# A change to a kernel

A Trainium2 kernel in raw Bass. Each change is traced through the code before it is run; then its result is given, and at the end why.

## The inputs

From the reference program:

~~~python
kernel_name = 'mk_macaron_d1_jaxref_r4_77af8a'
~~~

The reference program's inputs, by name, type and shape:

~~~text
L0_attn_hidden_states: float32 [8, 512, 256]
L0_attn_Wq: float32 [256, 256]
L0_attn_bq: float32 [256]
L0_attn_Wk: float32 [256, 256]
L0_attn_bk: float32 [256]
L0_attn_Wv: float32 [256, 256]
L0_attn_bv: float32 [256]
L0_attn_Wo: float32 [256, 256]
L0_attn_bo: float32 [256]
L0_attn_pos_bias: float32 [16, 128, 128]
L0_ffn_macro_w: float32 [256, 4]
L0_ffn_micro_w: float32 [4, 256, 2]
L0_ffn_gate_w: float32 [8, 256, 512]
L0_ffn_up_w: float32 [8, 256, 512]
L0_ffn_down_w: float32 [8, 512, 256]
~~~

## The kernel

This version passes the check below. Parts that the changes do not touch are left out, as marked.

~~~python
import concourse.bass as bass
from concourse import mybir
from contextlib import ExitStack
F32 = mybir.dt.float32
I32 = mybir.dt.int32
F16 = mybir.dt.float16
ALU = mybir.AluOpType
ACT = mybir.ActivationFunctionType
AX = mybir.AxisListType
P = 128
B, S, D = 8, 512, 256
T = B * S
NT = T // P
TB = S // P
DC = D // P
F = 512
FC = F // P
G, E = 4, 2
NEXP = G * E
NS = NT + G - 1
NR = G + NEXP
# ... lines 22 to 25 left out
W, STRIDE = 128, 64
# ... lines 27 to 33 left out
HS = 2 * HD
NB = 4
# ... lines 36 to 62 left out
def macaron_kernel(nc, x_in, Wq, bq, Wk, bk, Wv, bv, Wo, bo, pos_bias, macro_w, micro_w, gate_w, up_w, down_w, out):
    ctx = ExitStack()
    with ctx:
        def sb(name, shape, dt=F32):
            return ctx.enter_context(nc.sbuf_tensor(name, shape, dt))
        def sem(name):
            return ctx.enter_context(nc.semaphore(name))
# ... lines 70 to 86 left out
        ident = sb("ident", [P, P])
# ... lines 88 to 97 left out
        wr = sb("wr", [P, DC, NR])
        stage = sb("stage", [P, TB, RW])
        stage_i = stage[:].bitcast(I32)
        def rows_in(r, v):
            return v[:, bass.ds(r * TB, TB), :] if type(r) is not int else v[:, r * TB:(r + 1) * TB, :]
# ... lines 103 to 107 left out
        ex = sb("ex", [P, TB, NR])
        sg = sb("sg", [P, TB, NR])
# ... lines 110 to 122 left out
        place = sb("place", [P, TB, G])
# ... lines 124 to 135 left out
        sl = sb("sl", [P, E, F])
# ... lines 137 to 166 left out
        bv_t, bv_s = part(DC), part(DC, P)
        xb = part(TB, D)
        sbias = part(NB, HQ, W)
        prob = w_all[:, NMAT * CH:(NMAT + AHEAD) * CH].rearrange("p (u h k) -> p u h k", u=NB, h=HQ)
        qs1 = sb("qs1", [P, NPAIR * S // 2])
        qs = tuple(v.bitcast(F16).rearrange("p (a s) -> p a s", a=NPAIR)
                   for v in (part(NPAIR * S // 2), qs1[:]))
        kt = h16[:].rearrange("p e l f -> p (e l f)").rearrange("p (l c s) -> p l c s", l=2, c=DC)
        qt = hb[:].rearrange("p e f -> p (e f)").bitcast(F16).rearrange("p (l c s) -> p l c s", l=2, c=DC)
        va = (part(NWIN, H, HS), sb("va1", [P, NWIN, H, HS])[:])
        pt_s = part(2, HQ * W)
        nmax = part(NB, HQ)
        rsum = part(2, H)
        rinv = part(H)
        rexp = part(H, HD)
        vsum = part(DC * W)
        qkb = sb("qkb", [P, 3, DC])
        inv_count = part(NWIN)
        ct = part(2, DC, W)
        wo_s, bo_s = part(DC, D), part(D)
        assert NGU * CH >= at[0] and at[0] - DC * D - D >= NGU * CH * (G - 1) // G
        ctxt = (sb("ctxt0", [P, DC, S]), sb("ctxt1", [P, DC, S]))
        x16 = ctxt[1][:].rearrange("p c s -> p (c s)").bitcast(F16)[:, 0:2 * D].rearrange("p (l d) -> p l d", l=2)
        xt = ctxt[0][:].rearrange("p c s -> p (c s)").bitcast(F16)[:, 0:2 * 2 * D].rearrange("p (b l c t) -> p b l c t", b=2, l=2, c=DC)
# ... lines 191 to 196 stand in the diff
        norm_step, var_ready, rstd_ready = sem("norm_step"), sem("var_ready"), sem("rstd_ready")
        xa_ready, xnt_psum, xnt_ready = sem("xa_ready"), sem("xnt_psum"), sem("xnt_ready")
        logits_done, ex_ready, route_step = sem("logits_done"), sem("ex_ready"), sem("route_step")
        oh_ready, rank_done, pos_ready = sem("oh_ready"), sem("rank_done"), sem("pos_ready")
        scattered = [sem("scattered1"), sem("scattered2")]
        totals_done, table_step, tables_ready, pads_written = (sem("totals_done"), sem("table_step"),
                                                                 sem("tables_ready"), sem("pads_written"))
        pad_ready = sem("pad_ready")
        xs_loaded, xn_ready, x_high, x_split, x_turned = (sem("xs_loaded"), sem("xn_ready"), sem("x_high"), sem("x_split"),
                                                          sem("x_turned"))
        ew_ready = sem("ew_ready")
        wmax_found, wmax_turned, wmax_diag, wmax_spread = (sem("wmax_found"), sem("wmax_turned"), sem("wmax_diag"),
                                                           sem("wmax_spread"))
        scale_step, scales_ready, w_high, w_low, w_saved = (sem("scale_step"), sem("scales_ready"), sem("w_high"),
                                                            sem("w_low"), sem("w_saved"))
        gu_done, silu_done, h_ready = sem("gu_done"), sem("silu_done"), sem("h_ready")
        h_high, h_split = sem("h_high"), sem("h_split")
        h_turned = [sem("h_turned0"), sem("h_turned1")]
        turn_open = sem("turn_open")
        d_done, y_ready, y_scattered, y_free = sem("d_done"), sem("y_ready"), sem("y_scattered"), sem("y_free")
        aw_loaded, apads_made, nbias_ready, icount_made = (
            sem("aw_loaded"), sem("apads_made"), sem("nbias_ready"), sem("icount_made"))
        xb_loaded, res_loaded = sem("xb_loaded"), sem("res_loaded")
        proj_done, k_ready, q_ready, v_ready = sem("proj_done"), sem("k_ready"), sem("q_ready"), sem("v_ready")
        k_high, q_high, km_loaded, qs_loaded = sem("k_high"), sem("q_high"), sem("km_loaded"), sem("qs_loaded")
        qk_loaded, ratio_ready, root_ready, qk_step, qk_scaled = (sem("qk_loaded"), sem("ratio_ready"), sem("root_ready"),
                                                                  sem("qk_step"), sem("qk_scaled"))
        s_done, sb_ready, p_ready = sem("s_done"), sem("sb_ready"), sem("p_ready")
        pt_psum, pt_ready, pv_done = sem("pt_psum"), sem("pt_ready"), sem("pv_done")
        rinv_ready, rexp_ready, rb_done, vsum_ready, ct_ready = (
            sem("rinv_ready"), sem("rexp_ready"), sem("rb_done"), sem("vsum_ready"), sem("ct_ready"))
        va_shifted, res_biased = sem("va_shifted"), sem("res_biased")
        km_zero = sem("km_zero")
        k_out, q_out, bv_ready, bo_done, bo_ready = sem("k_out"), sem("q_out"), sem("bv_ready"), sem("bo_done"), sem("bo_ready")
        stats_ready, p_norm_step, p_route_step = sem("stats_ready"), sem("p_norm_step"), sem("p_route_step")
# ... lines 232 to 237 stand in the diff
            return b * 2 + (B - 2) if type(b) is not int or b > 1 else B + b
        def route_use(b):
            return b * 2 + (B + 3) if type(b) is not int or b < B - 2 else 2 * B + b
        def head(u, h):
            q = u % NQ
            return 8 * (q // 2) + q % 2 + 2 * h
        def by_pairs(v, m, a):
            return v.rearrange("p (a m b e i) -> p m a e b i", a=2, m=DC, b=2, e=2)[:, m, a]
        def in_pairs(v, m, a):
            return v[:, m * P:(m + 1) * P].rearrange("p (a e b i) -> p a e b i", a=2, e=2, b=2)[:, a]
        def bc(v, axis, shape):
            return v.unsqueeze(axis).to_broadcast(shape)
        class Chain:
            def __init__(self, eng, name, start):
                self.eng, self.name, self.start, self.n = eng, name, start, 0
            def __call__(self, ins):
                self.n += 1
                ins.then_inc(self.name, 1)
                self.eng.wait_ge(self.name, self.start + self.n)
        def flat(v):
            return v.rearrange("p a d -> p (a d)")
        PREP_AT = dict(stats0=-5, stats1=-4, norm=-4, norm0=-2, norm1=-1, turn_prep0=1, copy_prep0=1, turn_prep1=2,
                       copy_prep1=2, k0a=3, k0b=4, high_k0=4, low_k0=5, k1a=5, k1b=6, high_k1=6, low_k1=7, q0a=7, q0b=8,
                       high_q0=8, low_q0=9, q1a=9, q1b=10, high_q1=10, low_q1=11, v0=15, copy_v0=15, v1=16, copy_v1=16,
                       v2=17, copy_v2=17, v3=18, copy_v3=18)
        PREP_FIRST = dict(stats0=0, stats1=0, norm=0, norm0=2, norm1=3, turn_prep0=4, copy_prep0=4, turn_prep1=5, copy_prep1=5,
                          k0a=6, k0b=7, high_k0=7, low_k0=8, k1a=8, k1b=9, high_k1=9, low_k1=10, q0a=10, q0b=11, high_q0=11,
                          low_q0=12, q1a=12, q1b=13, high_q1=13, low_q1=14, v0=15, copy_v0=15, v1=16, copy_v1=16, v2=17,
# ... lines 266 to 277 stand in the diff
                for name, u in (ROUTE_LAST if owner == B - 1 else ROUTE_AT).items():
                    SIDE[owner * UNITS + u].append((name, owner))
            if owner < B - 1:
                for name, u in (PREP_AT if owner else PREP_FIRST).items():
                    SIDE[owner * UNITS + u].append((name, owner))
        def steps(unit):
            return SIDE[unit] if unit >= 0 else ()
        def ahead(b, u, last):
            if u + 2 < UNITS:
                return b, u + 2
            return None if last else (b + 1, u + 2 - UNITS)
        def all_batches(batch):
            for b in range(B):
                batch(b, b % 2, b == 0, b == B - 1)
        def tile_loop(eng, step, first_=1, end=NS // 2 - 1):
            with eng.Fori(first_, end) as i:
                for par in range(2):
                    step(i * 2 + par, par)
        def which(k):
            return 2 if k >= NGU else k % 2
        def beside(r):
            of = LOOK if r in LOOK else SPLIT
            n = NMAT // len(of)
            k = of.index(r) * n
            return range(k, k + n // 3), range(k + n // 3, k + n)
        block = ctx.enter_context(nc.Block())
        @block.sync
        def _(sp):
            def load_x(r, par):
                sp.dma_start(rows_in(r, tiles)[:, :, 0:D], x_in[bass.ds(r, 1)].rearrange("a (t p) d -> p (a t) d", p=P)
                             if type(r) is not int else x_in[r].rearrange("(t p) d -> p t d", p=P)).then_inc(x_loaded[par], 16)
            load_x(0, 0)
            load_x(1, 1)
            sp.dma_start(wr[:, :, 0:G], macro_w.rearrange("(c p) g -> p c g", p=P)).then_inc(wr_loaded, 16)
            for g in range(G):
                sp.dma_start(wr[:, :, G + E * g:G + E * g + E],
# ... lines 314 to 318 left out
            for e in range(NEXP):
                for k, w, chunks in ((2 * e, gate_w, DC), (2 * e + 1, up_w, DC), (NGU + e, down_w, FC)):
                    sp.dma_start(w32(k).rearrange("p (c n) -> p c n", c=chunks),
# ... lines 322 to 334 left out
            def ffn(n):
# ... lines 336 to 344 left out
                def load(j):
                    at_ = tile_start[0:1, bass.ds(j, 1)] if type(j) is not int else tile_start[0:1, j:j + 1]
                    row = sp.value_load(at_, min_val=0, max_val=SPARE)
                    dst = tiles[:, j, :] if type(j) is int else flat(tiles[:, bass.ds(j, 1), :])
# ... lines 349 to 353 left out
                def turn_x(j, par):
                    sp.wait_ge(x_split, j + (t0 + 1))
                    sp.sem_inc(turn_open, 1)
                    if type(j) is not int or t0 + j >= 2:
# ... lines 358 to 361 left out
                def turn_h(j, par, e):
                    sp.wait_ge(h_split, j * E + (t0 * E + e + 1))
                    sp.sem_inc(turn_open, 1)
                    if type(j) is not int or t0 + j >= 2:
# ... lines 366 to 372 left out
                def step(j, par, saving=False):
                    turn_h(j, par, 0)
                    if type(j) is not int or j + LOADS_AHEAD < NS:
                        load_after(j + LOADS_AHEAD)
                    if type(j) is not int or j + 2 < NS:
                        turn_x(j + 2, par)
                    turn_h(j, par, 1)
                    if saving:
                        save(j - 2)
# ... lines 382 to 398 left out
            def rows_of(b):
                if type(b) is int:
# ... lines 401 to 469 left out
        def _(pool):
            for v, c in ((ident, 0.0), (tri, 1.0), (ones, 1.0), (mhalf, -0.5), (pads, 0.0), (seen, 0.0)):
# ... lines 472 to 481 left out
            pool.affine_select(out=ident[:], in_=ident[:], compare_op=ALU.not_equal, fill=1.0, base=0,
# ... lines 483 to 597 left out
            def find_place(a, step):
                pool.wait_ge(placed, a + 1 + OPEN)
                step(pool.tensor_tensor(place[:], place[:], oh[:], ALU.mult))
                step(pool.tensor_tensor(halves[:], place[:, :, 0:G // 2], place[:, :, G // 2:G], ALU.add))
# ... lines 602 to 607 left out
            def side(s, b, par):
# ... lines 609 to 614 left out
                if s == "r_norm":
                    tok = token_no[:, bass.ds((b - 1) * TB, TB)] if type(b) is not int else token_no[:, (b - 1) * TB:b * TB]
                    norm(route_use(b - 1), stage[:, :, C_MEAN], stage[:, :, C_RSTD])
                    pool.tensor_copy(stage_i[:, :, C_TOK], tok).then_inc(tok_put, 1)
                if s == "choose0":
                    held[0] = choose(b - 1)
                if s in ("choose0", "choose1"):
                    held[1] = next(held[0])
                if s == "place":
# ... lines 624 to 626 left out
            def scatter_rows(b):
                pool.wait_ge(tok_put, b)
                scatter(b + (B - 1), route_use(b - 1), stage, B, scattered[1])
# ... lines 630 to 647 left out
                        side(s, owner, owner % 2)
            pool.tensor_tensor(minus_one[:], mhalf[:], mhalf[:], ALU.add).then_inc(minus_made, 1)
            pool.memset(topk_eps[:], TOPK_EPS).then_inc(minus_made, 1)
            pool.wait_ge(minus_made, 2)
            all_batches(batch)
            expand(B - 1, 1, NWIN - 1)
            accumulate(B - 1, 1, NWIN - 2)
            accumulate(B - 1, 1, NWIN - 1)
            scatter_rows(B - 1)
            power(route_use(B - 1), ln_t[:, 5, :], ln_t[:, 4, :], B + 1)
            scatter(2 * B - 1, route_use(B - 1), stage, B, scattered[1])
            ffn(1, out)
        @block.scalar
        def _(act):
            def high(k):
                if k >= AHEAD:
                    act.wait_ge(w_low, k - AHEAD + 1)
                i = which(k)
                nc.scalar.activation(w_part(k, 0), w32(k), ACT.Copy, scale=w_scale[:, i:i + 1]).then_inc(w_high, 1)
            def copy_xnt(k, dst=xnt, chunks=range(DC)):
                for c in chunks:
                    act.wait_ge(xnt_psum, k * DC + (c + 1 + OPEN))
                    nc.scalar.copy(dst[:, c, :], bank[6 + c][:]).then_inc(xnt_ready, 1)
            def exp_logits(r, lg):
# ... lines 672 to 677 stand in the diff
                    act.wait_ge(gu_done, j * E + (t0 * E + e + 1))
                    if not first_:
                        act.wait_ge(h_ready, j * E + (t0 * E + e - 1))
                    nc.scalar.activation(sl[:, e], bank[2 * e][:], ACT.Silu, scale=back[:, 0:1]).then_inc(silu_done, 1)
                def high_x(j):
                    act.wait_ge(xn_ready, j + (t0 + 1))
                    if type(j) is not int or t0 + j:
                        act.wait_ge(x_turned, j * 16 + t0 * 16)
                    nc.scalar.activation(x16[:, 0], xn[:], ACT.Copy, scale=X_SCALE).then_inc(x_high, 1)
                def high_h(j, e):
                    act.wait_ge(h_ready, j * E + (t0 * E + e + 1))
                    if type(j) is not int or t0 + j:
                        act.wait_ge(h_turned[e], j * 16 + t0 * 16)
                    nc.scalar.copy(h16[:, e, 0], hb[:, e]).then_inc(h_high, 1)
                def step(j, par):
                    silu(j, 0, type(j) is int and j == 0)
                    high_h(j, 0)
                    if type(j) is not int or j + 2 < NS:
                        high_x(j + 2)
                    silu(j, 1, type(j) is int and j == 0)
                    high_h(j, 1)
                nc.scalar.preload_act_table(ACT.Silu)
                high_x(0)
                high_x(1)
# ... lines 702 to 706 left out
            nc.scalar.preload_act_table(ACT.Exp)
            copy_xnt(0)
            with act.Fori(0, SPLIT[0]) as r:
                exp_logits(r, bank[2])
                copy_xnt(r + 1)
            act.wait_ge(scales_ready, 1)
            for r in SPLIT:
# ... lines 714 to 716 left out
                exp_logits(r, bank[2])
# ... lines 718 to 722 left out
            nc.scalar.preload_act_table(ACT.Exp)
            act.wait_ge(qk_scaled, 2)
            def high_k(b, m):
                act.wait_ge(proj_done, b * NPROJ + (m + 1))
                if m == 0 and (type(b) is not int or b):
                    act.wait_ge(km_loaded, b * (16 * K_COPIES))
                nc.scalar.activation(kt[:, 0, m, :], bank[6 + m][:], ACT.Identity, bias=qkb[:, 1, m:m + 1]).then_inc(k_high, 1)
            def high_q(b, m):
                act.wait_ge(proj_done, b * NPROJ + (DC + m + 1))
                if m == 0 and (type(b) is not int or b):
                    act.wait_ge(qs_loaded, b * (16 * Q_COPIES))
                nc.scalar.activation(qt[:, 0, m, :], bank[6 + m][:], ACT.Identity, bias=qkb[:, 2, m:m + 1]).then_inc(q_high, 1)
            def copy_v(b, par, t):
                def pairs(v):
                    return v.rearrange("p (a e i) -> p a e i", e=2, i=HD)
                act.wait_ge(proj_done, b * NPROJ + (2 * DC + t + 1))
                dst = va[par][:, 2 * t].rearrange("p (a b) (f i) -> p a (b f) i", b=2, i=HD)[:, :, 0:4:3, :]
                nc.scalar.copy(dst, pairs(bank[6 + t % 2][:, 0:D])).then_inc(v_ready, 1)
            def copy_values(b, par, n):
                act.wait_ge(pv_done, b * UNITS + (n + 1) * NQ)
                if n or type(b) is not int or b:
                    act.wait_ge(ct_ready, b * NWIN + n)
                nc.scalar.copy(vsum, bank[4 + (par + n) % 2][:, 0:DC * W]).then_inc(vsum_ready, 1)
            def side(s, b, par):
                first_, last = b == 0, b == B - 1
                if s in ("copy_route0", "copy_route1"):
                    copy_xnt(route_use(b - 1), xnt_r, (int(s[-1]),))
# ... lines 750 to 756 stand in the diff
                    high_k(b + 1, int(s[-1]))
                if s in ("high_q0", "high_q1"):
                    high_q(b + 1, int(s[-1]))
            def batch(b, par, first_, last):
                for u in range(UNITS):
                    n, q = divmod(u, NQ)
                    act.wait_ge(sb_ready, b * UNITS + (u + 1))
                    if u >= NB or not first_:
                        act.wait_ge(pt_psum, b * UNITS + (u - NB + 1))
                    for h in range(HQ):
                        a = nc.scalar.activation(prob[:, u % NB, h], sbias[:, u % NB, h], ACT.Exp,
                                                 bias=nmax[:, u % NB, h:h + 1], scale=-1.0,
                                                 accum_out=rsum[:, (par + n) % 2, head(u, h):head(u, h) + 1])
                    a.then_inc(p_ready, 1)
                    if q == 2:
                        if n:
                            copy_values(b, par, n - 1)
                        elif not first_:
                            copy_values(b - 1, 1 - par, NWIN - 1)
                    for s, owner in steps(b * UNITS + u - 2):
                        side(s, owner, owner % 2)
            copy_xnt(prep_use(0))
            high_k(0, 0)
            high_k(0, 1)
            high_q(0, 0)
            high_q(0, 1)
            act.wait_ge(q_ready, DC)
            for l in range(2):
                act.dma_start(spread[1, l].rearrange("q r n -> (q r) n"), qt[:, l].rearrange("p c s -> p (c s)")).then_inc(q_out, 16)
            act.wait_ge(apads_made, 2)
            for t in range(TB):
                copy_v(0, 0, t)
            act.wait_ge(q_out, 32)
            for t, part_ in enumerate((0, 0, 1)):
                r = 2 * HD * t
                act.dma_start(qs[0][r:r + 2 * HD].rearrange("p (q m) s -> p q (m s)", q=NQ), spread[1, part_].rearrange("q r n -> r q n")).then_inc(qs_loaded, 16)
# ... lines 793 to 799 stand in the diff
            for s in (xnt_psum, s_done, o_done):
                pe.sem_inc(s, OPEN)
            def transpose(dst, src):
                return nc.tensor.transpose(dst, src, ident[:])
            def turn_batch(k, chunks=range(DC)):
                pe.wait_ge(xa_ready, k * TB + TB)
                for c in chunks:
                    for t in range(TB):
                        tr = transpose(bank[6 + c][:, t * P:(t + 1) * P], xa[:, t, c * P:(c + 1) * P])
                    tr.then_inc(xnt_psum, 1)
            def logits(r, k, lg, src=xnt, tiles_of=range(TB)):
                pe.wait_ge(xnt_ready, k * DC + DC)
                for t in tiles_of:
                    for c in range(DC):
                        mm = nc.tensor.matmul(lg[:, t * NR:(t + 1) * NR], src[:, c, t * P:(t + 1) * P], wr[:, c, :],
# ... lines 815 to 820 stand in the diff
                nc.tensor.matmul(rk[:, 0:TB * G], ones[:], seen[:, 0:TB].rearrange("p t g -> p (t g)"),
                                 start=False, stop=True).then_inc(rank_done, 1)
            def ffn(n, tot):
                t0 = n * NS
                nc.tensor.matmul(tot[:, 0:G], ones[:], seen[:, TB], start=True, stop=True).then_inc(totals_done, 1)
                def parts(chunks):
                    return [(hl, hr, c) for hl, hr in ((0, 0), (0, 1), (1, 0)) for c in range(chunks)]
                def gate_up(j, par, g, e):
                    pe.wait_ge(x_turned, j * 16 + (t0 + 1) * 16)
                    if type(j) is not int or j:
                        pe.wait_ge(h_ready, j * E + (t0 * E + e - 1))
                    for w in range(2):
                        for i, (hx, hw, c) in enumerate(parts(DC)):
                            mm = nc.tensor.matmul(bank[2 * e + w][:], xt[:, par, hx, c, :],
                                                  flat(gu16[:, bass.ds(g * E + e, 1), w, hw, c, :]),
                                                  start=(i == 0), stop=(i == 3 * DC - 1))
                    mm.then_inc(gu_done, 1)
                def down(j, par, g, e):
                    pe.wait_ge(h_turned[e], j * 16 + (t0 + 1) * 16)
                    if e == 0:
                        pe.wait_ge(y_ready, j + t0 + OPEN)
                    for i, (hh, hw, f) in enumerate(parts(FC)):
                        mm = nc.tensor.matmul(bank[6][:, 0:D], htt[:, par, e, hh, f, :],
                                              flat(d16[:, bass.ds(g * E + e, 1), hw, f, :]),
                                              start=(e == 0 and i == 0), stop=(e == E - 1 and i == 3 * FC - 1))
                    mm.then_inc(d_done, 1)
                def group(j):
                    at_ = tile_group[0:1, j:j + 1] if type(j) is int else tile_group[0:1, bass.ds(j, 1)]
# ... lines 849 to 853 left out
                def step(j, par):
                    ga = group(j)
                    behind = type(j) is not int or j >= 2
                    gb = group(j - 2) if behind else None
                    gate_up(j, par, ga, 0)
                    if behind:
                        down(j - 2, par, gb, 0)
                    gate_up(j, par, ga, 1)
                    if behind:
                        down(j - 2, par, gb, 1)
# ... lines 864 to 875 left out
            with pe.Fori(0, SPLIT[0]) as r:
                logits(r, r, bank[2])
                turn_batch(r + 1)
                rank(r, bank[3])
            pe.wait_ge(wmax_found, 1)
            nc.tensor.transpose(bank[4][0:NSPAN, 0:P], wm[:], ident[:]).then_inc(wmax_turned, 1)
            pe.wait_ge(wmax_diag, 1)
            nc.tensor.matmul(bank[5][:, 0:NSPAN], ones[0:NSPAN, :], wmt[:, 1:NSPAN + 1], start=True, stop=True).then_inc(wmax_spread, 1)
            with pe.Fori(SPLIT[0], B - 1) as r:
                logits(r, r, bank[2])
                turn_batch(r + 1)
                rank(r, bank[3])
            logits(B - 1, B - 1, bank[2])
            rank(B - 1, bank[3])
            ffn(0, bank[2])
            pe.wait_ge(qk_scaled, 2)
            def project(m, w, chunks=range(DC)):
                for c in chunks:
                    mm = nc.tensor.matmul(bank[6 + m][:], w[:, c, m * P:(m + 1) * P], xnt[:, c, :],
                                          start=(c == 0), stop=(c == DC - 1))
                if c == DC - 1:
                    mm.then_inc(proj_done, 1)
            def project_v(t, ready):
                pe.wait_ge(*ready)
                for c in range(DC):
                    mm = nc.tensor.matmul(bank[6 + t % 2][:, 0:D], xnt[:, c, t * P:(t + 1) * P], wv_s[:, c, :],
                                          start=(c == 0), stop=(c == DC - 1))
                mm.then_inc(proj_done, 1)
            def project_out(b, par, t, ready=None):
# ... lines 905 to 910 left out
                for c in range(DC):
                    mm = nc.tensor.matmul(bank[6 + t % 2][:, 0:D], ctxt[par][:, c, t * P:(t + 1) * P], wo_s[:, c, :],
                                          start=(c == 0), stop=(c == DC - 1))
                mm.then_inc(o_done, 1)
            def scores(b, par, u, early):
# ... lines 916 to 921 left out
                for m in range(DC):
                    mm = nc.tensor.matmul(bank[u % 2][:, 2 * m * W:2 * (m + 1) * W].rearrange("p (h k) -> p h k", h=2),
# ... lines 924 to 926 left out
                mm.then_inc(s_done, 1)
            def turn(b, u, early):
# ... lines 929 to 931 left out
                for h in range(HQ):
                    tr = transpose(bank[2 + u % 2][:, h * W:(h + 1) * W], prob[:, u % NB, h])
                tr.then_inc(pt_psum, 1)
            def values(b, par, u, first_):
# ... lines 936 to 943 left out
                for h in range(HQ):
                    m, odd = divmod(q, 2)
                    mm = nc.tensor.matmul(bank[4 + (par + n) % 2][HS * h:HS * (h + 1), m * W:(m + 1) * W],
                                          va[par][:, n, head(u, h), :], pt_s[:, u % 2, h * W:(h + 1) * W],
                                          start=(odd == 0), stop=(odd == 1))
                mm.then_inc(pv_done, 1)
            def factors(b, par, n):
                pe.wait_ge(rexp_ready, b * NWIN + (n + 1))
                pe.wait_ge(vsum_ready, b * NWIN + (n + 1))
                for m in range(DC):
                    mm = nc.tensor.matmul(bank[4 + (par + n) % 2][:, (DC + m) * W:(DC + m + 1) * W],
                                          rexp[:, m * HC:(m + 1) * HC, :].rearrange("p h i -> p (h i)"), ident[:],
                                          start=True, stop=True)
                mm.then_inc(rb_done, 1)
            def side(s, b, par):
# ... lines 959 to 964 left out
                if s in ("k0a", "k0b", "k1a", "k1b"):
                    c = "ab".index(s[2])
                    pe.wait_ge(xnt_ready, prep_use(b + 1) * DC + (c + 1))
                    project(int(s[1]), wk_s, (c,))
                if s in ("q0a", "q0b", "q1a", "q1b"):
                    m, c = int(s[1]), "ab".index(s[2])
                    pe.wait_ge(k_ready, b * DC + (DC + m + 1))
                    project(m, wq_s, (c,))
                if s in ("v0", "v1", "v2", "v3"):
                    t = int(s[1])
                    if t >= 2:
                        project_v(t, (v_ready, b * TB + (TB + t - 1)))
                    elif first_:
                        project_v(t, (q_ready, b * DC + (DC + t + 1)))
                    else:
                        project_v(t, (res_ready, b * TB + (t - 1 + OPEN)))
                if s in ("o0", "o1", "o2", "o3"):
                    t = int(s[1])
                    if t >= 2:
                        project_out(b - 1, 1 - par, t)
                    elif last:
                        project_out(b - 1, 1 - par, t, ((xnt_ready, route_use(b - 2) * DC + DC), (placed, b - 1 + OPEN))[t])
                    else:
                        project_out(b - 1, 1 - par, t, (q_ready, b * DC + (DC + t + 1)))
                if s in ("turn_route0", "turn_route1"):
                    pe.wait_ge(res_ready, b * TB + OPEN)
# ... lines 991 to 998 stand in the diff
                for u in range(UNITS):
                    if ahead(b, u, last):
                        b2, u2 = ahead(b, u, last)
                        scores(b2, par if u2 > u else 1 - par, u2, False)
                    turn(b, u, first_ and u < 2)
                    if u:
                        values(b, par, u - 1, first_)
                    elif not first_:
                        values(b - 1, 1 - par, UNITS - 1, False)
                    if u % NQ == 3:
                        if u > NQ:
                            factors(b, par, u // NQ - 1)
                        elif not first_:
                            factors(b - 1, 1 - par, NWIN - 1)
                    for s, owner in steps(b * UNITS + u):
                        side(s, owner, owner % 2)
            turn_batch(prep_use(0))
            pe.wait_ge(xnt_ready, prep_use(0) * DC + DC)
            for m in range(DC):
                project(m, wk_s)
            for m in range(DC):
                pe.wait_ge(k_ready, m + 1)
                project(m, wq_s)
            pe.wait_ge(aw_loaded, 16 * ATTN_LOADS)
            pe.wait_ge(apads_made, 2)
            pe.wait_ge(bv_ready, 1)
            for c in range(DC):
                mm = nc.tensor.matmul(bank[5][:, 0:D], bv_s[:, c, :], wo_s[:, c, :], start=(c == 0), stop=(c == DC - 1))
            mm.then_inc(bo_done, 1)
            for t in range(TB):
                project_v(t, (q_ready, t + 1) if t < 2 else (v_ready, t - 1))
            pe.wait_ge(v_ready, TB)
            pe.wait_ge(bo_ready, 1)
            scores(0, 0, 0, True)
            scores(0, 0, 1, True)
            all_batches(batch)
            values(B - 1, 1, UNITS - 1, False)
            factors(B - 1, 1, NWIN - 1)
            for t in range(TB):
# ... lines 1038 to 1044 stand in the diff
        def _(dve):
            for s in (y_ready, res_ready, placed):
                dve.sem_inc(s, OPEN)
            def whole(parts):
                said = None
                for said in parts:
                    pass
                return said
            def norm_stats(k, src, mean, i=None):
                step = Chain(dve, norm_step, k * NORM_STEPS)
                for t in range(0 if i else TB):
                    if t == TB // 2:
                        yield
                    i = nc.vector.bn_stats(stats[:, t, :], src[:, t, 0:D])
                step(i)
                s, d, v, dd, _, var = (ln_t[:, n, :] for n in range(6))
                nc.vector.tensor_tensor(s, stats[:, :, 1], stats[:, :, 4], ALU.add)
                nc.vector.tensor_tensor(d, stats[:, :, 1], stats[:, :, 4], ALU.subtract)
                step(nc.vector.tensor_tensor(v, stats[:, :, 2], stats[:, :, 5], ALU.add))
                nc.vector.tensor_scalar(mean, s, 0.5, None, ALU.mult)
                nc.vector.scalar_tensor_tensor(out=dd, in0=d, scalar=0.25, in1=d, op0=ALU.mult, op1=ALU.mult)
                step(nc.vector.tensor_scalar(v, v, 1.0 / D, LN_EPS, ALU.mult, ALU.add))
                assert step.n == NORM_STEPS
                nc.vector.tensor_tensor(var, v, dd, ALU.add).then_inc(var_ready, 1)
            def normalise(k, src, mean, rstd, half=None):
                dve.wait_ge(rstd_ready, k + 1)
                dve.wait_ge(xnt_psum, k * DC + OPEN)
                for t in range(TB) if half is None else range(half * TB // 2, (half + 1) * TB // 2):
                    nc.vector.tensor_scalar(xa[:, t, :], src[:, t, 0:D], mean[:, t:t + 1], rstd[:, t:t + 1],
# ... lines 1074 to 1082 stand in the diff
                yield
                step(nc.vector.tensor_tensor(eqw[:], eq[:], bc(gweight[:], 1, [P, TB, G]), ALU.mult))
                step(nc.vector.tensor_reduce(first[:], eqw[:], AX.X, ALU.max))
                nc.vector.tensor_tensor(oh[:], eqw[:], bc(first[:], 2, [P, TB, G]), ALU.is_equal).then_inc(oh_made, 1)
                assert step.n == PICK_STEPS
            def tile_stats(k, src, t):
                if t == 0:
                    dve.wait_ge(rstd_ready, k)
                i = nc.vector.bn_stats(stats[:, t, :], src[:, t, 0:D])
                if t == TB - 1:
                    i.then_inc(stats_ready, 1)
            def stats_route(k, st, st_i, tile0):
                tok = token_no[:, bass.ds(tile0, TB)] if type(tile0) is not int else token_no[:, tile0:tile0 + TB]
                nc.vector.tensor_copy(st_i[:, :, C_TOK], tok)
                yield from norm_stats(k, st, st[:, :, C_MEAN])
            def norm_route(k, st, half=None):
# ... lines 1099 to 1106 stand in the diff
                yield step
                step(nc.vector.tensor_tensor(eqw[:], eq[:], bc(gweight[:], 1, [P, TB, G]), ALU.mult))
                step(nc.vector.tensor_reduce(first[:], eqw[:], AX.X, ALU.max))
                nc.vector.tensor_tensor(oh[:], eqw[:], bc(first[:], 2, [P, TB, G]), ALU.is_equal)
                step(nc.vector.tensor_copy(seen[:, 0], seen[:, TB]))
                for t in range(TB):
                    i = nc.vector.tensor_tensor(seen[:, t + 1], seen[:, t], oh[:, t], ALU.add)
                    if t < TB - 1:
                        step(i)
                i.then_inc(oh_ready, 1)
                yield step
                step(nc.vector.tensor_tensor(picked[:], sg[:, :, G:].rearrange("p t (g e) -> p t g e", g=G),
                                             bc(oh[:], 3, [P, TB, G, E]), ALU.mult))
                step(nc.vector.tensor_reduce(u01[:], picked[:].rearrange("p t g e -> p t e g"), AX.X, ALU.add))
                s, d, den, rc = (rs4[:, n, :] for n in range(4))
                nc.vector.tensor_scalar(d, best[:], TOPK_EPS, None, ALU.add)
                step(nc.vector.tensor_tensor(s, u01[:, :, 0], u01[:, :, 1], ALU.add))
                yield step
                step(nc.vector.scalar_tensor_tensor(out=den, in0=s, scalar=TOPK_EPS, in1=d, op0=ALU.add, op1=ALU.mult))
                step(nc.vector.reciprocal(rc, den))
                step(nc.vector.tensor_tensor(s, best[:], rc, ALU.mult))
                step(nc.vector.tensor_tensor(rows[:, :, C_W:C_W + E], u01[:], bc(s, 2, [P, TB, E]), ALU.mult))
                yield step
            def find_place(r, place_no, rk, step):
                dve.wait_ge(rank_done, r + 1)
                step(nc.vector.tensor_tensor(place[:], rk[:, 0:TB * G].rearrange("p (t g) -> p t g", g=G),
                                             bc(gcap[:], 1, [P, TB, G]), ALU.add))
                step(nc.vector.tensor_tensor(place[:], place[:], oh[:], ALU.mult))
                step(nc.vector.tensor_reduce(posf[:], place[:], AX.X, ALU.add))
                assert step.n == ROUTE_STEPS - 1, step.n
                dst = pos[:, place_no] if type(place_no) is int else flat(pos[:, bass.ds(place_no, 1)])
# ... lines 1138 to 1171 left out
            def ffn(n):
                t0 = n * NS
                def of_tile(v, j, lo, hi):
                    if type(j) is int:
                        return v[:, j, lo:hi]
                    return flat(v[:, bass.ds(j, 1), lo:hi])
                def norm_tile(j):
                    dve.wait_ge(xs_loaded, (j + (t0 + 1)) * 16)
                    if type(j) is not int or t0 + j:
# ... lines 1181 to 1187 left out
                def product(j, e):
                    dve.wait_ge(silu_done, j * E + (t0 * E + e + 1))
                    if type(j) is not int or t0 + j:
# ... lines 1191 to 1193 left out
                    nc.vector.scalar_tensor_tensor(out=hb[:, e], in0=bank[2 * e + 1][:], scalar=ew[:, e:e + 1],
                                                   in1=sl[:, e], op0=ALU.mult, op1=ALU.mult).then_inc(h_ready, 1)
                def expert_weights(j):
                    if type(j) is not int or j:
# ... lines 1198 to 1209 left out
                def step(j, par):
                    known = type(j) is int
                    product(j, 0)
                    if not known or j + 2 < NS:
                        norm_tile(j + 2)
                    low_h(j, 0)
                    if not known or j + 2 < NS:
                        low_x(j + 2)
                    product(j, 1)
                    if not known or j + 1 < NS:
                        expert_weights(j + 1)
                    if not known or j >= 2:
                        finish(j - 2)
                    low_h(j, 1)
# ... lines 1224 to 1241 left out
            def scales():
# ... lines 1243 to 1253 left out
                nc.vector.tensor_scalar(wmt[:, 1:NSPAN + 1], ident[0:NSPAN, 0:NSPAN], wmt[:, 0:1], None, ALU.mult).then_inc(wmax_diag, 1)
# ... lines 1255 to 1272 left out
            def route(r, x_count, between=None):
# ... lines 1274 to 1276 left out
                more = type(r) is not int or r < B - 1
# ... lines 1278 to 1327 left out
            def biased(b, u, early=False):
# ... lines 1329 to 1332 left out
                for h in range(HQ):
                    i = nc.vector.tensor_tensor_reduce(out=sbias[:, u % NB, h], in0=bank[u % 2][:, h * W:(h + 1) * W],
                                                       in1=nbias[:, head(u, h)], scale=1.0, scalar=BIG,
# ... lines 1336 to 1368 left out
            def side(s, b, par):
# ... lines 1370 to 1376 left out
                if s in ("r_norm0", "r_norm1"):
                    norm_route(route_use(b - 1), stage, int(s[-1]))
                if s in ("r_stats0", "r_stats1", "r_stats2", "r_stats3"):
                    t = int(s[-1])
                    dve.wait_ge(res_ready, b * TB + (t + 1 - TB) + OPEN)
                    tile_stats(route_use(b - 1), stage, t)
# ... lines 1383 to 1388 left out
                if s == "pick0":
                    picks[0] = pick(b - 1)
                if s in ("pick0", "pick1"):
                    next(picks[0], None)
                if s == "rank_base":
                    dve.wait_ge(rank_done, b + B)
                    nc.vector.tensor_tensor(place[:], bank[7][:, 0:TB * G].rearrange("p (t g) -> p t g", g=G),
# ... lines 1396 to 1434 left out
            normalise(route_use(B - 1), xb, mean_b[:], ln_t[:, 4, :])
# ... lines 1436 to 1462 left out
~~~

## The check

Each version is built for the chip and then run in the instruction-level simulator with its race detector on. The run must end, and the outputs must be finite and agree with the reference within bounds. A version can fail by a data race, a semaphore race, a deadlock, NaN or inf, wrong values, a read of memory that it has not written, or a refusal by the build. The simulator fills memory that was never written with NaN and refuses most reads of bytes that still belong to an earlier tile. The race detector takes semaphore waits and drains, with what follows from them, as order. Queue order serves between TensorE's matmuls and transposes, except in the row-tile case below; on another engine it does not order a compute instruction's write after an earlier compute instruction's read, whatever the distance. It also counts as data races, when nothing orders them, two engines on one PSUM bank and 32-partition quadrant, reads included; two matmuls from different row tiles of one tiling mode into one bank and quadrant; and two Pool instructions in which different Q7 cores both read or both write the same 16 partitions, the cores being counted from each operand's start partition. A wait on an engine's compute instruction covers its earlier compute instructions. Most reads of SBUF or PSUM bytes last written under another tensor's name are refused, padding included.

## Change 1, to the kernel above

~~~diff
--- before.py
+++ after.py
@@ -191,6 +191,7 @@
         htt = qs1[:].bitcast(F16).rearrange("p (b e l f t) -> p b e l f t", b=2, e=E, l=2, f=FC)
         bank = [ctx.enter_context(nc.psum_tensor(f"bank{i}", [P, 512], F32)) for i in range(8)]
         xnt_r = sl
+        ext = sl[0:NR, 0, :]
         const_made, spare_written = sem("const_made"), sem("spare_written")
         x_loaded = [sem("x_loaded0"), sem("x_loaded1")]
         wr_loaded, w_loaded, w_reloaded = sem("wr_loaded"), sem("w_loaded"), sem("w_reloaded")
@@ -232,6 +233,7 @@
         oh_made, placed, tok_put = sem("oh_made"), sem("placed"), sem("tok_put")
         pick_step, minus_made, piece_open = sem("pick_step"), sem("minus_made"), sem("piece_open")
         ctx_zero, acc_done, o_done, res_ready = sem("ctx_zero"), sem("acc_done"), sem("o_done"), sem("res_ready")
+        logits_turned = sem("logits_turned")
         batch_open, unit_open, scatter_open = sem("batch_open"), sem("unit_open"), sem("scatter_open")
         rows_ready = sem("rows_ready")
         def prep_use(b):
@@ -266,12 +268,12 @@
                           copy_v2=17, v3=18, copy_v3=18)
         ROUTE_AT = dict(residual=7, o0=11, o1=12, add0=12, o2=13, add1=13, r_stats0=13, o3=14, add2=14, r_stats1=14, add3=15,
                         r_stats2=15, r_stats3=16, r_norm=16, r_norm0=18, r_norm1=19, turn_route0=20, copy_route0=20,
-                        turn_route1=21, copy_route1=21, logits0=22, logits1=23, logits2=24, logits3=24, exp_logits=24, pick0=25,
+                        turn_route1=21, copy_route1=21, logits0=21, logits1=22, exp_logits=22, turn_logits=24, pick0=25,
                         pick1=26, choose0=26, choose1=27, rank=28, rank_base=29, place=29, scatter=29)
         ROUTE_LAST = dict(residual=6, o0=8, o1=9, add0=9, o2=10, add1=10, r_stats0=10, o3=11, add2=11, r_stats1=11, add3=12,
                           r_stats2=12, r_stats3=13, r_norm=13, residual_next=14, r_norm0=15, r_norm1=16, turn_route0=17,
-                          copy_route0=17, turn_route1=17, copy_route1=17, logits0=18, logits1=18, logits2=19, logits3=19,
-                          exp_logits=19, pick0=20, pick1=21, choose0=21, choose1=22, rank=23, rank_base=24, place=24)
+                          copy_route0=17, turn_route1=17, copy_route1=17, logits0=18, logits1=18,
+                          exp_logits=18, turn_logits=19, pick0=20, pick1=21, choose0=21, choose1=22, rank=23, rank_base=24, place=24)
         SIDE = [[] for _ in range(B * UNITS)]
         for owner in range(B):
             if owner:
@@ -672,6 +674,9 @@
                 act.wait_ge(logits_done, r + 1)
                 nc.scalar.activation(ex[:], lg[:, 0:TB * NR].rearrange("p (t r) -> p t r", r=NR),
                                      ACT.Exp, scale=-1.0).then_inc(ex_ready, 1)
+            def exp_spread(r, lg):
+                act.wait_ge(logits_done, r + 1)
+                nc.scalar.activation(ext, lg[0:NR, :], ACT.Exp, scale=-1.0).then_inc(ex_ready, 1)
             def ffn(n):
                 t0 = n * NS
                 def silu(j, e, first_=False):
@@ -750,7 +755,7 @@
                 if s in ("copy_v0", "copy_v1", "copy_v2", "copy_v3"):
                     copy_v(b + 1, 1 - par, int(s[-1]))
                 if s == "exp_logits":
-                    exp_logits(b + (B - 1), bank[7])
+                    exp_spread(b + (B - 1), bank[6])
                 if s in ("copy_prep0", "copy_prep1"):
                     copy_xnt(prep_use(b + 1), xnt, (int(s[-1]),))
                 if s in ("high_k0", "high_k1"):
@@ -793,7 +798,7 @@
             all_batches(batch)
             copy_values(B - 1, 1, NWIN - 1)
             copy_xnt(route_use(B - 1), xnt_r)
-            exp_logits(2 * B - 1, bank[7])
+            exp_spread(2 * B - 1, bank[6])
             ffn(1)
         @block.tensor
         def _(pe):
@@ -815,6 +820,17 @@
                                               start=(c == 0), stop=(c == DC - 1))
                 if t == TB - 1:
                     mm.then_inc(logits_done, 1)
+            def spread_logits(k, lg, chunks=range(DC)):
+                for c in chunks:
+                    pe.wait_ge(xnt_ready, k * DC + (c + 1))
+                    mm = nc.tensor.matmul(lg[0:NR, :], wr[:, c, :], xnt_r[:, c, :], start=(c == 0), stop=(c == DC - 1))
+                if c == DC - 1:
+                    mm.then_inc(logits_done, 1)
+            def turn_logits(r, lg):
+                pe.wait_ge(ex_ready, r + 1)
+                for t in range(TB):
+                    tr = nc.tensor.transpose(lg[:, t * NR:(t + 1) * NR], ext[:, t * P:(t + 1) * P], ident[0:NR, 0:NR])
+                tr.then_inc(logits_turned, 1)
             def rank(r, rk):
                 pe.wait_ge(oh_ready, r + 1)
                 nc.tensor.matmul(rk[:, 0:TB * G], tri[:], oh[:].rearrange("p t g -> p (t g)"), start=True, stop=False)
@@ -991,8 +1007,10 @@
                     if not last:
                         pe.wait_ge(v_ready, b * TB + 2 * TB)
                     turn_batch(route_use(b - 1), (int(s[-1]),))
-                if s in ("logits0", "logits1", "logits2", "logits3"):
-                    logits(b + (B - 1), route_use(b - 1), bank[7], xnt_r, (int(s[-1]),))
+                if s in ("logits0", "logits1"):
+                    spread_logits(route_use(b - 1), bank[6], (int(s[-1]),))
+                if s == "turn_logits":
+                    turn_logits(b + (B - 1), bank[7])
                 if s == "rank":
                     rank(b + (B - 1), bank[7])
             def batch(b, par, first_, last):
@@ -1038,7 +1056,8 @@
                 project_out(B - 1, 1, t, ((xnt_ready, route_use(B - 2) * DC + DC), (placed, B - 1 + OPEN), None, None)[t])
             pe.wait_ge(res_ready, B * TB + OPEN)
             turn_batch(route_use(B - 1))
-            logits(2 * B - 1, route_use(B - 1), bank[7], xnt_r)
+            spread_logits(route_use(B - 1), bank[6])
+            turn_logits(2 * B - 1, bank[7])
             rank(2 * B - 1, bank[6])
             ffn(1, bank[7])
         @block.vector
@@ -1074,9 +1093,9 @@
                                             ALU.subtract, ALU.mult).then_inc(xa_ready, 1)
             def pick(a):
                 step = Chain(dve, pick_step, a * PICK_STEPS)
-                dve.wait_ge(ex_ready, a + (B + 1))
+                dve.wait_ge(logits_turned, a + 1)
                 dve.wait_ge(pos_ready, a + B)
-                step(nc.vector.tensor_scalar(ex[:], ex[:], 1.0, None, ALU.add))
+                step(nc.vector.tensor_scalar(ex[:], bank[7][:, 0:TB * NR].rearrange("p (t r) -> p t r", r=NR), 1.0, None, ALU.add))
                 step(nc.vector.reciprocal(sg[:], ex[:]))
                 step(nc.vector.tensor_reduce(best[:], sg[:, :, 0:G], AX.X, ALU.max))
                 step(nc.vector.tensor_tensor(eq[:], sg[:, :, 0:G], bc(best[:], 2, [P, TB, G]), ALU.is_ge))
@@ -1099,8 +1118,12 @@
                 normalise(k, st, st[:, :, C_MEAN], st[:, :, C_RSTD], half)
             def choose(r, rows, k=None):
                 step = Chain(dve, route_step, (r if k is None else k) * ROUTE_STEPS)
-                dve.wait_ge(ex_ready, r + 1)
-                step(nc.vector.tensor_scalar(ex[:], ex[:], 1.0, None, ALU.add))
+                if k is None:
+                    dve.wait_ge(ex_ready, r + 1)
+                else:
+                    dve.wait_ge(logits_turned, B)
+                step(nc.vector.tensor_scalar(ex[:], ex[:] if k is None else bank[7][:, 0:TB * NR].rearrange("p (t r) -> p t r", r=NR),
+                                             1.0, None, ALU.add))
                 step(nc.vector.reciprocal(sg[:], ex[:]))
                 step(nc.vector.tensor_reduce(best[:], sg[:, :, 0:G], AX.X, ALU.max))
                 step(nc.vector.tensor_tensor(eq[:], sg[:, :, 0:G], bc(best[:], 2, [P, TB, G]), ALU.is_ge))
~~~

### Trace

1. The diff, hunk by hunk.
 - `ext = sl[0:NR, 0, :]`: a [12, 512] view of `sl`, on the bytes of `xnt_r[:, 0, :]`.
 - A new semaphore, `logits_turned`.
 - `ROUTE_AT`: logits0=21, logits1=22, exp_logits=22, turn_logits=24. `ROUTE_LAST`: 18, 18, 18, 19. logits2 and logits3 go.
 - ScalarE `exp_spread`: reads `lg[0:NR, :]` (bank 6), writes `ext`, increments `ex_ready`. Used in `side` and at the tail.
 - TensorE `spread_logits`: bank 6, partitions 0-11, 512 columns. `turn_logits`: four transposes into bank 7, columns 0-47.
 - TensorE `side` and tail call them.
 - VectorE `pick` and `choose` (with k) wait on `logits_turned` and read bank 7 into `ex`.

2. Shapes. In `spread_logits` the stationary is `wr[:, c, :]` [128, 12] and the moving operand is `xnt_r[:, c, :]` [128, 512], so the output is [12, 512] fp32, exactly one 2 KiB bank. In `turn_logits` the input is `ext[:, t*P:(t+1)*P]` [12, 128] with `ident[0:NR, 0:NR]`, so the output is [128, 12] at columns t*12. Row r of `ext` is column r of `wr`, so column t*12+r holds exp(-logit) for token t*128+p. That is the layout of the `ex` view "(t r)". Adding 1.0 gives the old value. Operands start at partition 0 and are fp32. VectorE's `tensor_scalar` takes one PSUM input.

3. Does `exp_spread` overwrite `xnt_r[:, 0]` while TensorE still reads it? `logits_done` rides on the c=1 matmul, issued after c=0's, and matmuls complete in order by the Trainium skill's tensor-engine page. ScalarE waits `logits_done` ≥ r+1. The write follows both reads.

4. Who next overwrites `ext`? The next route's `copy_xnt(..., xnt_r, (0,))` on ScalarE waits `xnt_psum`, incremented by transposes that TensorE issues after `turn_logits`. A wait on a TensorE compute instruction, here such a transpose, covers its earlier compute instructions, so the four reads are complete. At the tail the next writer is `silu`, which waits `gu_done`, again later on TensorE. ScalarE's own copy, then `ext`, then copy are linked through TensorE each time. `ext` is a slice of `sl`, so the bytes keep one name.

5. Bank 6 by hand, owner b=1: k = route_use(0) = 11. `turn_route0` (unit 20) fills bank 6; `copy_route0` reads it and takes `xnt_ready` to 23. logits0 waits 11*2+1 = 23 before writing bank 6, so that ScalarE read is over. logits1 waits 24. Is there another bank 6 writer inside the open group, units 21 to 22? Within unit 21 the list order is turn_route1 (bank 7), then logits0. Scores use banks 0-1, turns 2-3, values 4-5. Of the prep entries, v3 stops at 18 and the next owner's turn_prep0 is at its unit 1. The group stays whole. Then `exp_spread` reads bank 6, and TensorE waits `ex_ready` in `turn_logits` before any later bank 6 write (turn_prep0, o0, or tail `rank(2 * B - 1, bank[6])`).

6. Bank 7: `copy_route1` read it before `xnt_ready` reached 24, which logits1 waited for, so `turn_logits` writes a bank with no open ScalarE reader. VectorE's `pick` reads it after `logits_turned`. The next writer is `rank`, which waits `oh_ready`. The Pool body of `choose` is left out, but `pick` ends with `oh_made` on the `oh` that Pool needs, and `rank` already consumed that `oh` through this handshake. The first op of `pick` is a `step` completed before `oh_made`. At the tail the DVE `choose` itself raises `oh_ready` after its chained first op, then `rank` uses bank 6, and the totals in bank 7 follow that wait.

7. Counts. Phase one leaves `logits_done` and `ex_ready` at 8. Owner 1: r=8, ScalarE waits `logits_done` 9, TensorE waits `ex_ready` 9. `pick(0)` waits `logits_turned` 1. Owner 4: r=11, both wait 12, and pick(3) waits 4. Owner 7: r=14, both wait 15, and pick(6) waits 7. Tail: r=15, both wait 16, and `choose` waits B = 8; seven picks plus one make 8. The `choose` call site is left out. With k None and r=15 its `route_step` start would be 15*ROUTE_STEPS, which eight phase-one uses cannot reach, so k is passed there. Each semaphore counted here has one incrementing engine.

8. `xnt_ready` order: prep uses run 8, 9, 10, 12, ... 20 and route uses 11, 13, ... 21, 22, 23. Owner 2 does prep 12 and then route 13; owner 7 does 22; the tail does 23. The partial count k*DC+1 therefore means chunk 0 of that very use.

9. Could the earlier units deadlock? ScalarE runs sides of unit s after its exps of unit s+2; TensorE has issued scores up to u+2 before its sides at u. logits0 at 21 needs copy_route0, after exps 22, whose scores went out at unit 20. logits1 at 22 needs copy_route1, after exps 23, scores from unit 21. turn_logits at 24 needs exp at side 22, after exps 24. The old logits at 22 also waited for side 21's copy, so the slack is not smaller.

10. `ROUTE_LAST`: logits0 and logits1 at 18 need copies of side 17, after exps 19, scores from unit 17. exp is at side 18, after exps 20; turn_logits at 19 needs it, and scores 20 went out at unit 18. `pick0` stays at 20. Earlier it needed TensorE unit 19 and ScalarE after exps 21; now it needs unit 19 and exps 20. VectorE's unit loop is left out, but its new demand reaches no further ahead than the old one.

11. `ex` in phase two is written and read only by printed VectorE ops, chained by `step`; the write in `pick` follows the earlier reciprocal, which was also a `step`. Dropping the direct `ex_ready` wait loses nothing, since `logits_turned` follows TensorE's own `ex_ready` wait. The K=12 transposes share one row tile, and the neighbouring full-height work in bank 7 is separated from them by waits.

12. Weighing: no fault is found on the printed lines. The riskiest new access is `ext` written over `xnt_r` chunk 0, closed by `act.wait_ge(logits_done, r + 1)` before and `pe.wait_ge(ex_ready, r + 1)` with the later `xnt_psum` wait after. The remaining doubt lies in left-out VectorE and Pool lines. The version is expected to pass.

Verdict before the run: it passes the check (chance of passing: 87 in 100).

### Result

The version passed the check. It also gave the right result on a Trainium2 chip.

## Why change 1 passed

A near version failed with a data race:

~~~text
PsumBankConflict: PSUM bank conflict (core 0): PE WRITE(bank7) and the earlier Activation READ(bank7) both use PSUM bank 7, partitions 0-31, and nothing orders them: the earlier instruction is Activation instruction #480 and engine PE is only synchronized with Activation instructions through #475.
Prior Instruction I-3229 : ACT TensorCopy wait:S[xnt_psum]>=25 out=[dt.float32@sl_set+512:[[1024, 128], [1, 512]]] in=[dt.float32@bank7_set:[[512, 128], [1, 512]]]  update:S[xnt_ready]++1
[cut]
~~~

From that version to this one:

~~~diff
--- before.py
+++ after.py
@@ -756,5 +756,5 @@
                     copy_v(b + 1, 1 - par, int(s[-1]))
                 if s == "exp_logits":
-                    exp_spread(b + (B - 1), bank[7])
+                    exp_spread(b + (B - 1), bank[6])
                 if s in ("copy_prep0", "copy_prep1"):
                     copy_xnt(prep_use(b + 1), xnt, (int(s[-1]),))
@@ -799,5 +799,5 @@
             copy_values(B - 1, 1, NWIN - 1)
             copy_xnt(route_use(B - 1), xnt_r)
-            exp_spread(2 * B - 1, bank[7])
+            exp_spread(2 * B - 1, bank[6])
             ffn(1)
         @block.tensor
@@ -1009,5 +1009,5 @@
                     turn_batch(route_use(b - 1), (int(s[-1]),))
                 if s in ("logits0", "logits1"):
-                    spread_logits(route_use(b - 1), bank[7], (int(s[-1]),))
+                    spread_logits(route_use(b - 1), bank[6], (int(s[-1]),))
                 if s == "turn_logits":
                     turn_logits(b + (B - 1), bank[7])
@@ -1057,5 +1057,5 @@
             pe.wait_ge(res_ready, B * TB + OPEN)
             turn_batch(route_use(B - 1))
-            spread_logits(route_use(B - 1), bank[7])
+            spread_logits(route_use(B - 1), bank[6])
             turn_logits(2 * B - 1, bank[7])
             rank(2 * B - 1, bank[6])
~~~

The easiest place to break is the bank that `spread_logits` writes. Its first matmul, for chunk 0, waits only `pe.wait_ge(xnt_ready, k * DC + (c + 1))` with c = 0. That shows ScalarE's copy out of `bank[6 + c]` for c = 0, bank 6, is complete. It says nothing of the copy out of bank 7, which raises `xnt_ready` one further.

With `bank[6]` as target, chunk 0 waits for exactly the bank it overwrites. `turn_logits` writes bank 7 only after `logits1` has waited for `k * DC + 2` and after its own `ex_ready` wait.

The near version passed `bank[7]` to `spread_logits`. Its message names a TensorE write of bank 7 against an earlier ScalarE copy whose input is bank 7 and whose output is `sl_set+512`, chunk 1 of `xnt_r`; TensorE was synchronized with ScalarE only through #475, the copy being #480. The writer is likely the chunk 0 matmul; the message gives it no id.

The rule is the check's: two engines on one PSUM bank and quadrant, reads included, need an order. The Trainium skill's PSUM page says such overlap raises a hardware collision error on the chip.

The trace in hindsight. The forecast was right. Step 5 decided it: chunk 0's wait for 23 (11*2+1) covers the bank 6 copy, and step 6 adds the wait for 24 before bank 7 is written. Recounted, `logits_turned` ends at 8, `logits_done` and `ex_ready` at 16.

Step 12's "riskiest new access" is `ext` over `xnt_r`; the near version shows the tighter place was the bank of `spread_logits`, which step 5 had closed.

Step 6 rested partly on the left-out Pool body of `choose`, step 7 on the left-out call site of VectorE's `choose`, and steps 9 and 10 on VectorE's left-out unit loop. The pass settles those for the simulator; the chip run gave the right result.

To carry over. When a matmul group starts after a partial count of the copies out of several PSUM banks, check that the count its first matmul waits for, or one that TensorE waited for earlier, includes the copy out of the very bank it writes.
